# A change to a kernel

A Trainium2 kernel in raw Bass. Each change is traced through the code before it is run; then its result is given, and at the end why.

## The inputs

From the reference program:

~~~python
kernel_name = 'mk_gnn_preln_d4_gnn_r16_18b6f2'
~~~

The reference program's inputs, by name, type and shape:

~~~text
x: float32 [3125, 128]
src: int32 [100000]
dst: int32 [100000]
edge_attr_16: float32 [100000, 16]
edge_type_8: int32 [100000]
edge_weight: float32 [100000]
L0_gnn_W: float32 [128, 128]
L0_gnn_att_src: float32 [8, 16]
L0_gnn_att_dst: float32 [8, 16]
L0_gnn_bias: float32 [128]
L0_gnn_gamma: float32 [128]
L0_gnn_beta: float32 [128]
L1_gnn_comp1: float32 [8, 8]
L1_gnn_V1: float32 [8, 128, 128]
L1_gnn_bias1: float32 [128]
L1_gnn_comp2: float32 [8, 8]
L1_gnn_V2: float32 [8, 128, 128]
L1_gnn_bias2: float32 [128]
L2_gnn_Wq: float32 [128, 512]
L2_gnn_bq: float32 [512]
L2_gnn_Wk: float32 [128, 512]
L2_gnn_bk: float32 [512]
L2_gnn_Wv: float32 [128, 512]
L2_gnn_bv: float32 [512]
L2_gnn_Wskip: float32 [128, 128]
L2_gnn_bskip: float32 [128]
L2_gnn_Wbeta: float32 [384]
L2_gnn_gn_weight: float32 [128]
L2_gnn_gn_bias: float32 [128]
L2_gnn_gn_mean_scale: float32 [128]
L3_gnn_ee_w1: float32 [16, 128]
L3_gnn_ee_b1: float32 [128]
L3_gnn_ee_g1: float32 [128]
L3_gnn_ee_bb1: float32 [128]
L3_gnn_ee_w2: float32 [128, 128]
L3_gnn_ee_b2: float32 [128]
L3_gnn_mlp_w1: float32 [128, 128]
L3_gnn_mlp_b1: float32 [128]
L3_gnn_mlp_g1: float32 [128]
L3_gnn_mlp_bb1: float32 [128]
L3_gnn_mlp_w2: float32 [128, 128]
L3_gnn_mlp_b2: float32 [128]
L3_gnn_mlp_g2: float32 [128]
L3_gnn_mlp_bb2: float32 [128]
~~~

## The kernel

This version passes the check below. Parts that the changes do not touch are left out, as marked.

~~~python
import functools
from contextlib import ExitStack
import concourse.bass as bass
from concourse import mybir
F32 = mybir.dt.float32
I32 = mybir.dt.int32
ALU = mybir.AluOpType
ACT = mybir.ActivationFunctionType
AX_X = mybir.AxisListType.X
P = 128
N = 3125
E = 100000
D = 128
NT = -(-N // P)
# ... lines 15 to 17 left out
ST = -(-E // SUPER)
SS = 416
K = 2 * SS
SETS = K // 8
NQ = 4
JB = 104
assert ST + NT - 1 <= SS and SS == 4 * JB and SETS % NQ == 0
# ... lines 25 to 33 left out
PR = PC * PB
assert NB + TN - 1 <= PR and PR % 4 == 0
# ... lines 36 to 42 stand in the diff
        def sb(name, shape, dt=F32):
            return ctx.enter_context(nc.sbuf_tensor(name, shape, dt))
# ... lines 45 to 56 left out
        X = sb("X", [P, NW])
        H = sb("H", [P, NW])
        HT = sb("HT", [P, NP])
        idx_a = sb("idx_a", [P, PR], I32)
        idx_b = sb("idx_b", [P, PR], I32)
        idx_src, idx_row = idx_a[:, 0:K], idx_b[:, 0:2 * ST]
        idx_pair, npair = idx_a[:, 0:PR], idx_b[0:1, 0:PR]
        idx_last = idx_a[:, 0:2 * ST]
        drel = sb("drel", [P, K])
        wgt = sb("wgt", [P, K])
        pair_e = sb("pair_e", [P, PC], I32)
        pair_base = sb("pair_base", [P, PC])
        ntile = sb("ntile", [1, SS], I32)
        estep = sb("estep", [1, SS], I32)
        extra = sb("extra", [P, 1216])
        att = sb("att", [P, K * 8])
        ident = sb("ident", [P, P])
# ... lines 74 to 79 stand in the diff
        PS = ctx.enter_context(nc.psum_tensor("PS", [P, 4096], F32))
        drel_rows = dram("drel_rows", [SS, SUPER])
        key_rows = dram("key_rows", [SS, SUPER])
        src_rows = dram("src_rows", [SS, SUPER])
        n_rows = dram("n_rows", [4, JB], I32)
        e_rows = dram("e_rows", [4, JB], I32)
# ... lines 86 to 93 left out
        pair_n = dram("pair_n", [PC, PB], I32)
# ... lines 95 to 97 left out
        edge_sum = dram("edge_sum", [P, NW])
        rel_w = dram("rel_w", [2, P, R_REL * D])
        EW = small[0:17, 0:D]
        asb, node, away = extra[:, 0:D], extra[:, D:D + NT], extra[:, D + 32:D + 32 + NT]
        DIST = [extra[:, 192 + 512 * i:704 + 512 * i] for i in range(2)]
# ... lines 103 to 105 left out
        def v3(ap, n=D):
# ... lines 107 to 112 stand in the diff
            return eng.dma_start(dst, src.partition_broadcast(P))
# ... lines 114 to 135 left out
        def stage_norm(name, table=False, then=None, beside=None):
# ... lines 137 to 140 left out
            sq, es = A[:, N0 + 128:N0 + 128 + NW], A[:, N0 + 128 + NW:N0 + 128 + 2 * NW]
# ... lines 142 to 229 left out
        def node_sum(pe, src, dst, s_in, s_out):
            for g, (first, last) in enumerate(GROUPS):
                pe.wait_ge(s_in, g + 1)
                for a in range(first, last):
# ... lines 234 to 236 left out
        def stage_begin():
# ... lines 238 to 241 left out
            iota_i = A[:, 0:P].bitcast(I32)
            pidx_i = A[:, P:P + 1].bitcast(I32)
            j_i = A[:, 132:136].bitcast(I32)
            s_i = A[0:1, 144:144 + ST].bitcast(I32)
            last_i = A[0:1, 544:544 + ST].bitcast(I32)
# ... lines 247 to 250 left out
            e_i, n_i = A[:, 2176:2180].bitcast(I32), A[:, 2180:2184].bitcast(I32)
            tile_i, sidx_f = A[0:1, 2200:2200 + ST].bitcast(I32), A[0:1, 2600:2600 + ST]
# ... lines 253 to 256 left out
            s_w, s_mm, s_ev, s_st, s_tab, s_ad = (sem("g0_" + x) for x in ("w", "mm", "ev", "st", "tab", "ad"))
            o = 12288
            mu, lvar, std = A[:, o:o + NT], A[:, o + 32:o + 32 + NT], A[:, o + 64:o + 64 + NT]
            sq = A[:, o + 128:o + 128 + NW]
            o += 128 + NW
            tab = A[:, o:o + NT * 136].rearrange("p (t f) -> p t f", f=136)
            o += NT * 136 + 8
# ... lines 264 to 271 stand in the diff
                    sp.dma_start(last_i, t["dst"][:, SUPER - 1:SUPER].rearrange("s o -> o s"),
# ... lines 273 to 275 left out
                    sp.dma_start(X[0:NLAST, (NT - 1) * D:NW], node_view(t["x"], False)).then_inc(s_x, 16)
# ... lines 277 to 300 left out
                def _(pool):
                    nc.gpsimd.iota(iota_i, [[1, P]], base=0, channel_multiplier=0)
# ... lines 303 to 306 left out
                    nc.gpsimd.affine_select(out=ident[:], in_=ones[:], compare_op=ALU.is_equal, fill=0.0, base=0,
# ... lines 308 to 311 left out
                    for n, name in enumerate(("dst", "src", "weight")):
                        for b in range(4):
                            o = raw[n][0:JB, b * SUPER:(b + 1) * SUPER]
                            pool.indirect_dma_start(
                                out=o if name == "weight" else o.bitcast(I32), out_offset=None, in_=t[name],
# ... lines 317 to 336 left out
                def _(dve):
                    ch = Chain("c_setup", dve)
                    dve.memset(X[:, (NT - 1) * D:NW], 0.0).then_inc(s_zero, 1)
# ... lines 340 to 345 stand in the diff
                    ch(dve.tensor_scalar(node, iota_row[:, 0:NT], float(P), pidx[:, 0:1], ALU.mult, ALU.add))
# ... lines 347 to 350 left out
                    ch(dve.tensor_scalar(key, key, float(NT - 1), None, ALU.min))
# ... lines 352 to 358 left out
                    ch(dve.tensor_scalar(nf, nf, float(NT - 1), None, ALU.min))
                    ch(dve.tensor_scalar(oob, ej, float(ST), 1.0e6, ALU.is_ge, ALU.mult))
                    ch(dve.tensor_scalar(ej, ej, float(ST - 1), None, ALU.min))
                    dve.tensor_copy(e_i, ej)
                    ch(dve.scalar_tensor_tensor(base, nf, float(P), oob, ALU.mult, ALU.add))
# ... lines 364 to 381 left out
                    dve.tensor_copy(sl[3][0:JB, :], raw[0][0:JB, :].bitcast(I32))
                    ch(dve.tensor_copy(sl[1][0:JB, :], raw[1][0:JB, :].bitcast(I32)))
# ... lines 384 to 393 left out
                    for i, dst in enumerate((drel, idx_src, wgt)):
# ... lines 395 to 400 left out
                    ch(dve.tensor_reduce(ad.rearrange("p (t h) -> p t h", h=8),
                                         dsts.rearrange("p (t h c) -> p t h c", t=NT, c=16), AX_X, ALU.add))
                @block.tensor
                def _(pe):
# ... lines 405 to 411 left out
                    for i, src in enumerate((sl[0], sl[1], raw[2])):
                        for g in range(2):
                            pe.wait_ge(s_ev, min(2 * i + g + 1, 7))
                            for b in range(4):
                                o = (2 * i + g) * 512 + b * JB
                                ins = nc.tensor.transpose(PS[:, o:o + JB],
                                                          src[0:JB, b * SUPER + g * P:b * SUPER + (g + 1) * P],
# ... lines 419 to 425 stand in the diff
            RG, GROUPS_N, W, WY = plain.RG, -(-ST // 4), 2 * D + 1, D + 1
            ACC = A[:, 0:NT * W]
# ... lines 428 to 430 left out
            Y = [A[:, o + 8 * WY * i:o + 8 * WY * (i + 1)].rearrange("p (k f) -> p k f", f=WY) for i in range(2)]
# ... lines 432 to 438 stand in the diff
            stage_sems.extend(full)
# ... lines 440 to 443 left out
            with nc.Block() as block:
# ... lines 445 to 481 left out
                def _(act):
# ... lines 483 to 485 left out
                    for s in range(SETS):
# ... lines 487 to 492 left out
                                                       PS[:, b:b + 512].rearrange("p (k f) -> p k f", f=D), ACT.Relu)
# ... lines 494 to 500 stand in the diff
                def _(pe):
# ... lines 502 to 519 left out
                    for s in range(SETS):
# ... lines 521 to 529 left out
                        for u, e in enumerate(at):
# ... lines 531 to 533 left out
                            for g in range(2):
                                k = 2 * u + g
                                nc.tensor.matmul(PS[:, b:b + D], MW[s % 2][:, k * P:(k + 1) * P],
# ... lines 537 to 543 stand in the diff
                def _(dve):
                    ch = Chain("s2_c", dve)
# ... lines 546 to 552 left out
                    ch(dve.memset(ACC, 0.0))
                    ahead.vector(dve)
                    turns.vector(dve)
                    def onehots(s):
                        if s >= 2:
# ... lines 558 to 565 stand in the diff
                        if s + 1 < SETS:
                            onehots(s + 1)
# ... lines 568 to 571 left out
                        for u, n in enumerate(tiles):
                            ss = 4 * s + u
                            dve.wait_ge(sum_done, ss + 1)
                            for v, (lo, hi) in enumerate(((0, W // 2), (W // 2, W))):
                                if ss or v:
                                    dve.wait_ge(add_done, 2 * ss + v)
                                a = ACC[:, bass.ds(n * W + lo, hi - lo)]
                                dve.tensor_tensor(a, a, PS[:, u * 512 + lo:u * 512 + hi], ALU.add).then_inc(add_done, 1)
            return ACC
        def stage_gat(ad, aside):
            LAG, RG = 8, 12
            CH = SETS // 4
            RS, W = 4, 136
            B7 = PS[:, 3584:4096]
            EXP = [PS[:, 2560 + 512 * i:2816 + 512 * i] for i in range(2)]
            G = A[:, 256:256 + RG * 1088]
# ... lines 588 to 596 stand in the diff
            EX = [att[:, 2560 + 256 * i:2816 + 256 * i] for i in range(2)]
            XS, SC, DX = (att[:, 3072 + 256 * i:3328 + 256 * i] for i in range(3))
            RST = att[:, 3840:4097]
            KEY = [att[:, 4104 + 128 * i:4232 + 128 * i] for i in range(2)]
            FM, LM = att[:, 4360:4488], att[:, 4488:4616]
            pq, f8 = att[:, 4616:4620], att[:, 4624:4632]
            e1 = [att[:, 4640 + 64 * i:4704 + 64 * i] for i in range(2)]
            o = 4768
            T33, L33, R33 = (att[0:2, o + 136 * i:o + 136 * i + 132] for i in range(3))
            o += 408
            F32_, LB, RB, PV, QV = (att[0:2, o + 128 * i:o + 128 * (i + 1)] for i in range(5))
            o += 640
            OH, BD = att[0:2, o:o + 128], att[0:2, o + 128:o + 136]
            mx, dd, fx = (att[0:2, o + 136 + 4 * i:o + 140 + 4 * i] for i in range(3))
            delta = att[0:2, o + 148:o + 150]
            r0 = att[0:2, o + 152:o + 152 + CH]
            assert o + 200 <= 6080
            NS, QUADS = 4, SETS // 8
            SEL = [H[:, 512 * i:512 * (i + 1)] for i in range(NS)]
            SRC = [H[:, 2048 + 512 * i:2560 + 512 * i] for i in range(2)]
            ROWS_T, WS = att[:, 6080:6592], idx_b[:, 0:P].bitcast(F32)
            BANK = PS[:, 2048:2560]
            quad_src = src_rows.rearrange("(m u v) e -> m u v e", u=4, v=8)
            s_src = [sem(f"f_src{q}") for q in range(2)]
# ... lines 621 to 627 stand in the diff
            (mt_done, s_ab, mm_done, read_done, e_done, t1_done, x_done, mask_done, f_done, t2_done, r_done, d_ready,
# ... lines 629 to 647 left out
            with nc.Block() as block:
                @block.sync
                def _(sp):
# ... lines 651 to 663 left out
                    sp.dma_start(kf, slots[:, 0:1].rearrange("c o -> o c").to_broadcast([2, K]),
                                 allow_slow_non_contiguous=True).then_inc(s_row, 16)
                    sp.dma_start(kl, slots[:, P - 1:P].rearrange("c o -> o c").to_broadcast([2, K]),
# ... lines 667 to 691 left out
                    sp.dma_start(X[0:NLAST, (NT - 1) * D:NW], node_view(t["x"], False)).then_inc(s_keep, 16)
# ... lines 693 to 706 left out
                def _(act):
# ... lines 708 to 722 left out
                    def distance(j):
# ... lines 724 to 728 left out
                        nc.scalar.activation(DIST[j % 2], SRC[q % 2], ACT.Abs, bias=away[:, c:c + 1]
                                             ).then_inc(dist_done, 1)
                    def select(j):
# ... lines 732 to 735 left out
                        nc.scalar.activation(SEL[i % NS], DIST[j % 2], ACT.Relu, bias=ones[:, 0:1], scale=-1.0
# ... lines 737 to 787 left out
                def _(dve):
                    ch = Chain("f_c", dve)
                    relation = aside.vector(dve)
                    dve.memset(ACC, 0.0).then_inc(add_done, 1)
                    def flags():
                        dve.wait_ge(s_row, 48)
                        ch(dve.memset(cont[:, 0:1], -BIG))
                        ch(dve.tensor_tensor(cont[:, 1:K], kf[:, 1:K], kl[:, 0:K - 1], ALU.not_equal))
                        ch(dve.tensor_scalar(cont[:, 1:K], cont[:, 1:K], -BIG, None, ALU.mult))
                        ch(dve.tensor_tensor(kl, kf, kl, ALU.not_equal))
                        ch(dve.tensor_scalar(kl, kl, -BIG, None, ALU.mult))
                        ch(dve.tensor_tensor(back[:, 0:K - 1], cont[:, 1:K], kl[:, 0:K - 1], ALU.add))
                        ch(dve.memset(back.rearrange("p (c j) -> p c j", j=32)[:, :, 31:32], -BIG))
                        ch(dve.tensor_tensor(link, cont, kl, ALU.add))
# ... lines 802 to 824 left out
                    def chain(c):
# ... lines 826 to 829 left out
                        dve.tensor_copy(l3[:, :, 1:33], bc_mid(link[:, sl], 4))
                        dve.tensor_copy(b3, bc_mid(back[:, sl], 4))
                        dve.tensor_scalar(OH, iota_row[0:2, :], r0[:, c:c + 1], None, ALU.is_equal)
# ... lines 833 to 859 left out
                    def rescale(c):
                        n = dve.value_load(ntile[0:1, 16 * c:16 * c + 1], min_val=0, max_val=NT - 1)
                        a = ACC[:, bass.ds(n * W, W)].rearrange("p (h c) -> p h c", c=17)
                        dve.wait_ge(add_done, 16 * c + 1)
                        ch(dve.scalar_tensor_tensor(a, bc_in(f8, 17), 1.0, a, ALU.add, ALU.mult))
                    def add_up(s):
# ... lines 866 to 868 left out
                        for u, n in enumerate(tiles):
# ... lines 870 to 872 left out
                            a, b = ACC[:, bass.ds(n * W, W)], (ss % RS) * 512
                            dve.tensor_tensor(a, a, PS[:, b:b + W], ALU.add).then_inc(add_done, 1)
                    def weigh(s):
# ... lines 876 to 883 stand in the diff
                        dve.wait_ge(full[s % RG], landed_count(s))
# ... lines 885 to 889 left out
                    def select(q, c):
# ... lines 891 to 895 left out
                        dve.tensor_scalar(SEL[i % NS], SRC[q % 2], node[:, c:c + 1], None, ALU.is_equal
# ... lines 897 to 939 left out
                def _(pe):
                    def score_products(s):
# ... lines 942 to 948 left out
                        for k in range(8):
                            ins = nc.tensor.matmul(B7[:, k * 8:k * 8 + 8], MT[s % 2][:, k * P:(k + 1) * P],
                                                   ad[:, bass.ds(tiles[k // 2] * 8, 8)], start=True, stop=True)
# ... lines 952 to 980 left out
                    def sums(s, half):
                        for u in range(2 * half, 2 * half + 2):
                            ss = 4 * s + u
                            if ss >= RS:
                                pe.wait_ge(add_done, ss - RS + 2)
# ... lines 986 to 992 stand in the diff
                    def pick(q, c):
# ... lines 994 to 1024 left out
                                turn(s // 8 + 1)
            return ACC
# ... lines 1027 to 1035 stand in the diff
            s_first, s_pos, m_done, sum_done = (sem(name + x) for x in ("_first", "_pos", "_m", "_s"))
            with nc.Block() as block:
                @block.sync
                def _(sp):
                    sp.dma_start(v3(first), bias.unsqueeze(0).unsqueeze(0).to_broadcast([P, 4, D])).then_inc(s_first, 16)
# ... lines 1041 to 1059 left out
                def _(dve):
# ... lines 1061 to 1064 left out
                    for s in range(SETS):
                        if s in parts:
                            parts[s]()
                        if s == RM:
                            turns.vector(dve)
                        m = M[s % RM]
                        if s >= RM:
# ... lines 1072 to 1079 stand in the diff
                    parts = aside.tensor(pe)
                    turns.tensor(pe)
                    pe.wait_ge(s_first, 16)
                    for b in range(7):
                        nc.tensor.matmul(PS[:, b * 512:(b + 1) * 512], ident[:], first, start=True, stop=True)
                    pe.wait_ge(s_pos, 1)
                    for s in range(SETS):
# ... lines 1087 to 1094 left out
                            pe.wait_ge(full[s % RG], 128 * (s // RG) + 16 * min(8, 2 * ST - 8 * s))
                        for u, (n, e) in enumerate(zip(tiles, at)):
# ... lines 1097 to 1103 stand in the diff
        def stage_last_sum(name, table):
            RG, RM, NS, GROUPS_N, QUADS = 16, 4, 8, -(-ST // 4), ST // 16
            G = A[:, 0:RG * 1024]
            o = RG * 1024
            SEL = [A[:, o + 512 * i:o + 512 * (i + 1)] for i in range(NS)]
            o += 512 * NS
# ... lines 1110 to 1119 stand in the diff
            s_src = [sem(f"{name}_src{q}") for q in range(2)]
# ... lines 1121 to 1129 left out
            with nc.Block() as block:
# ... lines 1131 to 1151 left out
                def _(act):
                    def distance(j):
# ... lines 1154 to 1158 left out
                        nc.scalar.activation(DIST[j % 2], SRC[q % 2], ACT.Abs, bias=away[:, c:c + 1]
                                             ).then_inc(dist_done, 1)
                    def select(j):
# ... lines 1162 to 1165 left out
                        nc.scalar.activation(SEL[i % NS], DIST[j % 2], ACT.Relu, bias=ones[:, 0:1], scale=-1.0
# ... lines 1167 to 1188 left out
                def _(dve):
                    dve.memset(zeros, 0.0).then_inc(s_zero, 1)
                    dve.tensor_scalar(pos, estep[:], 4 * RG - 1, None, ALU.bitwise_and).then_inc(s_pos, 1)
                    def select(q, c):
# ... lines 1193 to 1197 left out
                        dve.tensor_scalar(SEL[i % NS], SRC[q % 2], node[:, c:c + 1], None, ALU.is_equal
# ... lines 1199 to 1201 left out
                    for s in range(SETS):
# ... lines 1203 to 1205 left out
                        m = M[s % RM]
# ... lines 1207 to 1214 stand in the diff
                    def pick(q, c):
# ... lines 1216 to 1230 left out
                    for b in range(7):
                        nc.tensor.matmul(PS[:, b * 512:(b + 1) * 512], ident[:], zeros, start=True, stop=True)
# ... lines 1233 to 1236 left out
                    for s in range(SETS):
# ... lines 1238 to 1248 left out
                        for u, (n, e) in enumerate(zip(tiles, at)):
# ... lines 1250 to 1256 stand in the diff
        def bn_vector(dve, ch, Z, gamma, beta, v, mean_scale=None, by_group=None):
# ... lines 1258 to 1292 left out
        def stage_gat_end(ACC):
            s_w = sem("g1_w")
            bn = bn_sems("g1")
            a4 = ACC.rearrange("p (t h c) -> p t h c", t=NT, h=8)
            Z, SQ = A[:, 0:NW], A[:, NW:2 * NW]
            rd = A[:, 2 * NW:2 * NW + NT * 8]
            o = 2 * NW + 256
# ... lines 1300 to 1329 left out
        class PlainRows:
            RG = 16
            def __init__(self, name, wr, groups, base, load):
                self.GROUPS, self.BLOCKS, self.base, self.load = groups, 8 * groups, base, load
                self.full = [lasting_sem(f"{name}_g{q}") for q in range(self.RG)]
                self.wr = wr
                self.idx = small[:, 128:128 + self.BLOCKS].bitcast(I32)
                self.typ = small[:, 160:160 + self.BLOCKS]
                self.s_ix, self.s_tab = sem(name + "_ix"), sem(name + "_tab")
            def loads(self, sp):
                if self.load:
                    sp.dma_start(self.idx, t["src_t"][:, 0:self.BLOCKS]).then_inc(self.s_ix, 16)
            def store(self, sp, s_h):
                sp.wait_ge(s_h, 7)
                sp.dma_start(tab_x.rearrange("(t p) f -> p t f", p=P), v3(H[:])).then_inc(self.s_tab, 16)
            def gpsimd(self, pool):
                if self.load:
                    pool.wait_ge(self.s_ix, 16)
                pool.wait_ge(self.s_tab, 16)
                for c in range(self.BLOCKS):
                    pool.indirect_dma_start(
                        out=A[:, self.base + c * D:self.base + (c + 1) * D], out_offset=None, in_=tab_x,
                        in_offset=bass.IndirectOffsetOnAxis(ap=self.idx[:, c:c + 1], axis=0)
                    ).then_inc(self.full[c // 8], 16)
        class PlainTurns:
# ... lines 1355 to 1408 left out
            def masks(self, dve):
                m3 = self.mask.rearrange("p (b r) -> p b r", r=R_REL)
                dve.tensor_tensor(m3, bc_in(self.plain.typ, R_REL), bc_mid(iota_row[:, 0:R_REL], self.plain.BLOCKS),
                                  ALU.is_equal).then_inc(self.s_mask, 1)
# ... lines 1413 to 1428 left out
        class RelRows:
            def __init__(self, plain=None):
                self.s_ix = sem("rr_ix")
                self.typ = att[:, 0:2 * ST].bitcast(I32)
# ... lines 1433 to 1436 left out
            def vector(self, dve):
# ... lines 1438 to 1440 left out
                dve.scalar_tensor_tensor(idx_row, idx_row, float(R_REL), self.typ, ALU.mult, ALU.add)
# ... lines 1442 to 1528 left out
        class EdgeSum:
            def __init__(self, name, ACC):
                self.s_t, self.s_te, self.s_mm, self.s_out, self.s_x, self.s_b, self.s_s = (
                    sem(name + x) for x in ("_t", "_te", "_mm", "_out", "_x", "_b", "_s"))
                self.a3 = ACC.rearrange("p (t f) -> p t f", f=257)
                o = TN4 * 129 + 28
                self.ft = A[:, o:o + NW]
                self.sum = att[:, 1024:1024 + NW]
                self.degree = att[:, 1024 + NW:1024 + NW + NT]
# ... lines 1538 to 1566 left out
            def vector_last(self, dve, first, last):
                for a in range(first, last):
# ... lines 1569 to 1571 left out
                    ins.then_inc(self.s_s, 1)
        class QueryWeights:
# ... lines 1574 to 1580 stand in the diff
                self.src = HT[0:PB, 528:528 + PC * P]
# ... lines 1582 to 1615 left out
            def scalar(self, act):
                scale = -(float(D) ** -0.5)
# ... lines 1618 to 1629 left out
        class PairGathers:
            RG, W, AHEAD = 12, 129, 6
            def __init__(self):
                o = TN4 * self.W
                self.G = A[:, o:o + self.RG * 4 * self.W]
                self.ahead_end = o + self.AHEAD * 4 * self.W
                self.full = [lasting_sem(f"a_g{q}") for q in range(self.RG)]
            def gather(self, pool, g):
                for u in range(4):
                    o = ((g % self.RG) * 4 + u) * self.W
# ... lines 1640 to 1643 left out
        class Queries:
            def __init__(self, edges, pairs):
# ... lines 1646 to 1650 left out
                assert pairs.ahead_end <= o
                self.u = [A[:, o + 2048 * j:o + 2048 * (j + 1)] for j in range(4)]
                self.m, self.v, self.b, self.beta = QUERY_M
# ... lines 1654 to 1733 left out
        def stage_attention(pairs):
            NG, RG, RU, W = PR // 4, pairs.RG, 6, pairs.W
            ACC = A[:, 0:TN4 * W]
            o = TN4 * W
            G = pairs.G
            o += RG * 4 * W
# ... lines 1740 to 1746 left out
            T = [A[:, o + 4 * W * i:o + 4 * W * (i + 1)].rearrange("p (u e) -> p u e", e=W) for i in range(2)]
            o += 8 * W
            nf, hot = att[:, 4096:4096 + PR], att[0:TN, 5120:5120 + PR]
            assert o <= ARENA
            reset, cp = att[:, 0:2 * PR], att[:, 2 * PR:3 * PR]
            r2 = reset.rearrange("p (j v) -> p j v", v=2)
            o = 3 * PR
            rm = [att[:, o + 8 * i:o + 8 * (i + 1)] for i in range(4)]
            rr = [att[:, o + 32 + 8 * i:o + 40 + 8 * i] for i in range(4)]
            dd = [att[:, o + 64 + 4 * i:o + 68 + 4 * i] for i in range(4)]
            ff = [att[:, o + 80 + 4 * i:o + 84 + 4 * i] for i in range(8)]
            ct = att[0:TN, o + 128:o + 256]
            ni = att[:, o + 256:o + 257].bitcast(I32)
            nb = att[:, o + 257:o + 258]
# ... lines 1761 to 1764 left out
            (s_nf, s_ct, s_hot, s_cp, s_cpe, s_one, s_nb, turn_done, xt_done, score_done, mask_done, t_done, d_done,
             p_done, f_done, back_done, pb_done, sum_done, acc_done) = (sem("a_" + x) for x in (
                 "nf", "ct", "hot", "cp", "cpe", "one", "nb", "tn", "xt", "sc", "mk", "t", "d", "p", "f", "bk", "pb",
                 "sum", "acc"))
            rows = pair_d.rearrange("j e -> (j e)").unsqueeze(0)
            with nc.Block() as block:
# ... lines 1771 to 1795 left out
                def _(pe):
# ... lines 1797 to 1802 left out
                    def turn(g):
# ... lines 1804 to 1806 left out
                        for u in range(4):
                            o, b = ((g % RG) * 4 + u) * W, (g % 2) * 512 + u * P
# ... lines 1809 to 1891 left out
                def _(dve):
                    ch = Chain("a_c", dve)
                    dve.memset(G.rearrange("p (k f) -> p k f", f=W)[:, :, D:W], 1.0).then_inc(s_one, 1)
# ... lines 1895 to 1904 left out
                    dve.tensor_scalar(hot, nf[0:TN, :], pidx[0:TN, 0:1], None, ALU.is_equal).then_inc(s_hot, 1)
# ... lines 1906 to 2103 left out
        class PairPlan:
            def __init__(self):
                self.s_ld, self.s_key, self.s_kb, self.s_n, self.s_st = (
                    sem("pp_" + x) for x in ("ld", "key", "kb", "n", "st"))
                self.last = H[0:1, 800:800 + NB].bitcast(I32)
# ... lines 2109 to 2113 left out
                self.n_i = HT[0:PB, o + 4 * PC:o + 5 * PC].bitcast(I32)
# ... lines 2115 to 2127 left out
            def vector(self, dve):
                ch = Chain("pp_c", dve)
                def keys():
# ... lines 2131 to 2135 left out
                    ch(dve.tensor_scalar(self.key, self.key, float(TN - 1), None, ALU.min))
                    dve.tensor_tensor(self.key, self.key, self.step, ALU.add).then_inc(self.s_key, 1)
                def counts():
                    dve.wait_ge(self.s_kb, 32)
                    ch(dve.tensor_scalar(self.jf, iota_row[0:PB, 0:PC], float(PB), pidx[0:PB, 0:1], ALU.mult, ALU.add))
# ... lines 2141 to 2144 left out
                    ch(dve.tensor_scalar(self.nf, self.nf, float(TN - 1), None, ALU.min))
                    ch(dve.tensor_scalar(self.oob, self.ej, float(NB), 1.0e6, ALU.is_ge, ALU.mult))
                    ch(dve.tensor_scalar(self.ej, self.ej, float(NB - 1), None, ALU.min))
                    dve.tensor_copy(pair_e[0:PB, :], self.ej)
                    ch(dve.scalar_tensor_tensor(pair_base[0:PB, :], self.nf, float(TW), self.oob, ALU.mult, ALU.add))
                    dve.tensor_copy(self.n_i, self.nf).then_inc(self.s_n, 1)
                return {40: keys, 44: counts}
        class PairRows:
            def __init__(self):
                self.s_g, self.s_d, self.s_s, self.s_st = (sem("pr_" + x) for x in ("g", "d", "s", "st"))
                w = PC * P
                self.di, self.si = (A[0:PB, w * i:w * (i + 1)].bitcast(I32) for i in range(2))
# ... lines 2157 to 2179 left out
        class RelationWeights:
            def __init__(self, base):
                self.s_wl, self.s_wr, self.s_ws = (sem("e_" + x) for x in ("wl", "wr", "ws"))
                self.v = [A[:, base + 2112 * i:base + 2112 * i + 1024] for i in range(2)]
                self.wr = [A[:, base + 2112 * i + 1024:base + 2112 * i + 2048] for i in range(2)]
                self.cb = [A[:, base + 2112 * i + 2048:base + 2112 * i + 2112] for i in range(2)]
                assert base + 4224 <= ARENA
            def loads(self, sp):
                for i in range(2):
                    sp.dma_start(self.v[i].rearrange("i (b o) -> i b o", b=R_REL),
                                 t[f"L1_gnn_V{i + 1}"].rearrange("b i o -> i b o")).then_inc(self.s_wl, 16)
                    bcast_load(sp, self.cb[i], t[f"L1_gnn_comp{i + 1}"].rearrange("r b -> (r b)")).then_inc(self.s_wl, 16)
            def stores(self, sp):
                for i in range(2):
                    sp.wait_ge(self.s_wr, i + 1)
                    sp.dma_start(rel_w[i], self.wr[i]).then_inc(self.s_ws, 16)
                sp.wait_ge(self.s_ws, 32)
            def vector(self, dve):
                ch = Chain("e_relc", dve)
                def relation_weights(i, first, last):
                    dve.wait_ge(self.s_wl, 64)
                    for b in range(first, last):
                        for r in range(R_REL):
                            o, src = self.wr[i][:, r * D:(r + 1) * D], self.v[i][:, b * D:(b + 1) * D]
                            c = self.cb[i][:, r * R_REL + b:r * R_REL + b + 1]
                            if b == 0:
                                ins = dve.tensor_scalar(o, src, c, None, ALU.mult)
                            else:
                                ins = dve.scalar_tensor_tensor(o, src, c, o, ALU.mult, ALU.add)
                        if b < R_REL - 1:
                            ch(ins)
                    if last == R_REL:
                        ins.then_inc(self.s_wr, 1)
                return (lambda: relation_weights(0, 0, 4), lambda: relation_weights(0, 4, 8),
                        lambda: relation_weights(1, 0, 4), lambda: relation_weights(1, 4, 8))
        class EdgeStatistics:
            def __init__(self):
                (self.s_ld, self.s_cs, self.s_m, self.s_cen, self.s_gm, self.s_g, self.s_r, self.s_rc, self.s_t, self.s_tw, self.s_v,
                 self.s_var, self.s_std, self.s_row, self.s_row2) = (
                    sem("e_" + x) for x in ("ld", "cs", "m", "cen", "gm", "g", "r", "rc", "t", "tw", "v", "var", "std",
                                            "row", "row2"))
                self.at = A[0:EP, 16384:16384 + EQ * 16]
                B, o = att, 4096
                self.w1 = B[0:16, o:o + D]
                self.g1, self.bb1, self.b1 = (B[0:17, o + (2 + i) * D:o + (3 + i) * D] for i in range(3))
                self.mean = B[:, o + 640:o + 656]
                self.mcol = B[0:16, o + 656:o + 657]
                self.var, self.std = B[0:16, o + 768:o + 896], B[0:16, o + 896:o + 1024]
                self.row = B[0:1, o + 1024:o + 1152]
                self.gm, self.bm, self.selm = B[:, o + 1152:o + 1280], B[:, o + 1280:o + 1408], B[:, o + 1408:o + 1424]
                self.cov, self.tw = B[0:16, o + 1424:o + 1440], B[0:16, o + 1536:o + 1664]
                self.dm = B[0:16, o + 1664:o + 1680]
                self.cs = B[0:EP, o + 672:o + 688]
                self.ri, self.pi, self.fi = (B[:, o + 1792 + 128 * i:o + 1920 + 128 * i].bitcast(I32) for i in range(3))
                self.rf, self.pf, self.qf = (B[:, o + 2176 + 128 * i:o + 2304 + 128 * i] for i in range(3))
            def loads(self, sp):
                sp.dma_start(self.at, t["attr"].rearrange("(p q) f -> p (q f)", p=EP)).then_inc(self.s_ld, 16)
                sp.dma_start(self.w1, t["L3_gnn_ee_w1"]).then_inc(self.s_ld, 16)
                for d, n in ((self.g1, "g1"), (self.bb1, "bb1"), (self.b1, "b1")):
# ... lines 2239 to 2274 left out
            def vector(self, dve):
                ch = Chain("e_c", dve)
                mean, std, row, cov = self.mean, self.std, self.row, self.cov
                def masks():
                    ch(dve.tensor_copy(self.ri, iota_row[:]))
                    ch(dve.tensor_copy(self.pi, pidx[:, 0:1].to_broadcast([P, P])))
                    ch(dve.tensor_scalar(self.fi, self.pi, 15, None, ALU.bitwise_and))
                    dve.tensor_copy(self.qf, self.fi)
                    ch(dve.tensor_copy(self.rf, self.ri))
                    ch(dve.tensor_tensor(self.selm, self.qf[:, 0:16], self.rf[:, 0:16], ALU.is_equal))
                    ch(dve.tensor_scalar(self.ri, self.ri, 4, None, ALU.arith_shift_right))
                    ch(dve.tensor_scalar(self.pi, self.pi, 4, None, ALU.arith_shift_right))
                    dve.tensor_copy(self.pf, self.pi)
                    ch(dve.tensor_copy(self.rf, self.ri))
                    ch(dve.tensor_tensor(self.bm, self.pf, self.rf, ALU.is_equal))
# ... lines 2290 to 2320 left out
        def stage_mlp(Z):
            cols = [(512 * g, min(512 * g + 512, N)) for g in range(7)]
            Y, SQ = [A[:, NW * i:NW * (i + 1)] for i in (1, 2)], [A[:, NW * i:NW * (i + 1)] for i in (3, 4)]
            R = A[:, 5 * NW:6 * NW]
            o = 6 * NW
# ... lines 2326 to 2331 left out
            s_w, s_h, s_t, s_te, s_back, s_out, s_st = (sem("m_" + x) for x in ("w", "h", "t", "te", "back", "out", "st"))
            s_mm, s_y, s_mean, s_sq, s_var, s_std, s_sc, s_z = (
                [sem(f"m{i + 1}_{x}") for i in range(2)] for x in ("mm", "y", "mean", "sq", "var", "std", "sc", "z"))
            with nc.Block() as block:
                @block.sync
                def _(sp):
# ... lines 2338 to 2347 left out
                    sp.dma_start(node_view(out, False), Z[0:NLAST, (NT - 1) * D:NW]).then_inc(s_st, 16)
                    sp.wait_ge(s_st, 64)
                @block.tensor
                def _(pe):
# ... lines 2352 to 2357 left out
                    for g, (first, last) in enumerate(GROUPS):
                        pe.wait_ge(s_z[1], g + 1)
                        for a in range(first, last):
# ... lines 2361 to 2385 left out
                def _(dve):
# ... lines 2387 to 2404 left out
                    for g, (first, last) in enumerate(GROUPS):
                        dve.wait_ge(s_back, g + 1)
                        n, c = (NLAST if g == 6 else P), slice(first * D, last * D)
# ... lines 2408 to 2418 stand in the diff
        end_stage()
        plain = PlainRows("p2", PLAIN_W, 3, PLAIN_AT, False)
        stage_rel_end("b1", RelTable("r2", 1, 16384, PairRows(), plain=plain))
        end_stage()
        ACC = stage_edges(tab_rel, EW, QueryWeights(), plain)
        end_stage()
        edges = EdgeSum("b2", ACC)
# ... lines 2426 to 2428 left out
        ACC = stage_attention(pairs)
        end_stage()
        stage_transformer_end(ACC)
# ... lines 2432 to 2436 left out
        stage_mlp(A[:, 0:NW])
# ... lines 2438 to 2471 left out
~~~

## The check

Each version is built for the chip and then run in the instruction-level simulator with its race detector on. The run must end, and the outputs must be finite and agree with the reference within bounds. A version can fail by a data race, a semaphore race, a deadlock, NaN or inf, wrong values, a read of memory that it has not written, or a refusal by the build. The simulator fills memory that was never written with NaN and refuses most reads of bytes that still belong to an earlier tile. The race detector takes semaphore waits and drains, with what follows from them, as order. Queue order serves between TensorE's matmuls and transposes, except in the row-tile case below; on another engine it does not order a compute instruction's write after an earlier compute instruction's read, whatever the distance. It also counts as data races, when nothing orders them, two engines on one PSUM bank and 32-partition quadrant, reads included; two matmuls from different row tiles of one tiling mode into one bank and quadrant; and two Pool instructions in which different Q7 cores both read or both write the same 16 partitions, the cores being counted from each operand's start partition. A wait on an engine's compute instruction covers its earlier compute instructions. Most reads of SBUF or PSUM bytes last written under another tensor's name are refused, padding included.

## Change 1, to the kernel above

~~~diff
--- before.py
+++ after.py
@@ -36,7 +36,7 @@
 GATHERS = -(-ST // 4)
 FAR, FLOOR = 2.0 ** 60, 2.0 ** 58
 NW = NT * D
-ARENA = 30720
+ARENA = 30612
 def build(nc, t, out):
     ctx = ExitStack()
     with ctx:
@@ -74,6 +74,8 @@
         ones = sb("ones", [P, P])
         lastmask = sb("lastmask", [P, P])
         iota_row = sb("iota_row", [P, P])
+        iota_odd = sb("iota_odd", [P, 132])
+        iota_129 = iota_odd[:].rearrange("p (j i) -> p j i", i=44)[:, :, 0:43]
         pidx = sb("pidx", [P, 1])
         small = sb("small", [P, 192])
         A = sb("arena", [P, ARENA])
@@ -107,6 +109,11 @@
             return ap.rearrange("p (t f) -> p t f", f=n)
         def bc_in(ap, n):
             return ap.unsqueeze(len(ap.shape)).to_broadcast(list(ap.shape) + [n])
+        BW = P + 1
+        def onehot(dve, m, k, *scalars):
+            return dve.tensor_scalar(m[:, k * BW:(k + 1) * BW], iota_129, *scalars)
+        def block_of(m, k):
+            return m[:, k * BW:k * BW + P]
         def bc_mid(ap, n):
             return ap.unsqueeze(1).to_broadcast([ap.shape[0], n, ap.shape[1]])
         def bcast_load(eng, dst, src):
@@ -264,8 +271,8 @@
             w, adb = A[:, o:o + D], A[:, o + 2 * D:o + 3 * D]
             o += 3 * D
             srcs, dsts = A[:, o:o + NW], A[:, o + NW:o + 2 * NW]
-            assert o + 2 * NW <= 30464
-            ad = A[:, 30464:30464 + NT * 8]
+            assert o + 2 * NW <= 30356
+            ad = A[:, 30356:30356 + NT * 8]
             with nc.Block() as block:
                 @block.sync
                 def _(sp):
@@ -340,6 +347,8 @@
                     dve.memset(ones[:], 1.0).then_inc(s_const, 1)
                     dve.wait_ge(s_iota, 1)
                     dve.tensor_copy(iota_row[:], iota_i)
+                    for j in range(3):
+                        dve.tensor_scalar(iota_odd[:, 44 * j:44 * j + 43], iota_i[:, 0:43], float(43 * j), None, ALU.add)
                     dve.tensor_copy(jf, j_i)
                     dve.tensor_copy(sidx_f, s_i)
                     ch(dve.tensor_copy(pidx[:], pidx_i))
@@ -419,7 +428,7 @@
                                                           ident[0:JB, 0:JB])
                             ins.then_inc(s_tp, 1)
             return ad
-        QUERY_M = att[:, 5128:5640], att[:, 5640:5644], att[:, 5644:5648], att[0:4, 5648:5649]
+        QUERY_M = att[:, 5160:5672], att[:, 5672:5676], att[:, 5676:5680], att[0:4, 5680:5681]
         EDGE_W = [A[:, 30104 + D * i:30104 + D * (i + 1)] for i in range(3)]
         PLAIN_AT, PLAIN_W = 6432, A[:, 29000:30024]
         def stage_edges(table, edge_w, ahead, plain):
@@ -432,7 +441,8 @@
             o += 16 * WY
             GE = A[:, o:o + NQ * 1024]
             assert o + NQ * 1024 <= 29000
-            M, MW = ([att[:, 2048 * j + 1024 * i:2048 * j + 1024 * (i + 1)] for i in range(2)] for j in range(2))
+            M = [att[:, 8 * BW * i:8 * BW * (i + 1)] for i in range(2)]
+            MW = [att[:, 16 * BW + 1024 * i:16 * BW + 1024 * (i + 1)] for i in range(2)]
             pos, need = HT[0:1, 0:SS].bitcast(I32), HT[0:1, SS:SS + SETS].bitcast(I32)
             turns = PlainTurns("s2_pl", plain, 1560)
             full = plain.full
@@ -494,7 +504,7 @@
                         ins.then_inc(r_done, 1)
                         act.wait_ge(m_done, s + 1)
                         for k in range(8):
-                            ins = nc.scalar.activation(MW[s % 2][:, k * P:(k + 1) * P], M[s % 2][:, k * P:(k + 1) * P],
+                            ins = nc.scalar.activation(MW[s % 2][:, k * P:(k + 1) * P], block_of(M[s % 2], k),
                                                        ACT.Copy, scale=wgt[:, 8 * s + k:8 * s + k + 1])
                         ins.then_inc(w_done, 1)
                 @block.tensor
@@ -537,7 +547,7 @@
                                                  G[:, bass.ds(e * (2 * D) + g * D, D)], start=(g == 0), stop=(g == 1))
                             for g in range(2):
                                 k = 2 * u + g
-                                ins = nc.tensor.matmul(PS[:, b + D:b + W], M[s % 2][:, k * P:(k + 1) * P],
+                                ins = nc.tensor.matmul(PS[:, b + D:b + W], block_of(M[s % 2], k),
                                                        Y[s % 2][:, k, :], start=(g == 0), stop=(g == 1))
                             ins.then_inc(sum_done, 1)
                 @block.vector
@@ -558,8 +568,7 @@
                             dve.wait_ge(sum_done, 4 * (s - 1))
                         for k in range(8):
                             c = 8 * s + k
-                            ins = dve.tensor_scalar(M[s % 2][:, k * P:(k + 1) * P], iota_row[:], drel[:, c:c + 1], None,
-                                                    ALU.is_equal)
+                            ins = onehot(dve, M[s % 2], k, drel[:, c:c + 1], None, ALU.is_equal)
                         ins.then_inc(m_done, 1)
                     onehots(0)
                     for s in range(SETS):
@@ -588,9 +597,10 @@
             o = 256 + RG * 1088
             DB = [A[:, o + 1024 * i:o + 1024 * (i + 1)] for i in range(2)]
             MT = [A[:, o + 2048 + 1024 * i:o + 3072 + 1024 * i] for i in range(2)]
-            M = [A[:, o + 4096 + 1024 * i:o + 5120 + 1024 * i] for i in range(2)]
-            ACC = A[:, o + 6144:o + 6144 + NT * W]
-            o += 6144 + NT * W
+            M = [A[:, o + 4096 + 8 * BW * i:o + 4096 + 8 * BW * (i + 1)] for i in range(2)]
+            o += 4096 + 16 * BW
+            ACC = A[:, o:o + NT * W]
+            o += NT * W
             assert o <= 24576
             Y = [att[:, 1088 * i:1088 * (i + 1)].rearrange("p (k h c) -> p k h c", k=8, h=8) for i in range(2)]
             E = [HT[:, 2560 + 256 * i:2816 + 256 * i] for i in range(2)]
@@ -621,7 +631,7 @@
             dist_done, sel_act, sel_dve, pick_done, rows_done, turned, freed, made, s_ws, s_keep = (
                 sem("f_" + x) for x in ("dist", "sela", "seld", "pick", "rows", "turned", "freed", "made", "ws", "keep"))
             kf, kl, cont = (HT[0:2, K * i:K * (i + 1)] for i in range(3))
-            link, back = A[0:2, 28800:28800 + K], A[0:2, 29632:29632 + K]
+            link, back = A[0:2, 28692:28692 + K], A[0:2, 29524:29524 + K]
             full = [sem(f"f_g{q}") for q in range(RG)]
             s_db = [sem(f"f_db{q}") for q in range(2)]
             s_kd = [sem(f"f_kd{q}") for q in range(2)]
@@ -876,8 +886,7 @@
                         if s >= 2:
                             dve.wait_ge(sum_done, 4 * (s - 1))
                         for k in range(8):
-                            ins = dve.tensor_scalar(M[s % 2][:, k * P:(k + 1) * P], iota_row[:],
-                                                    drel[:, 8 * s + k:8 * s + k + 1], None, ALU.is_equal)
+                            ins = onehot(dve, M[s % 2], k, drel[:, 8 * s + k:8 * s + k + 1], None, ALU.is_equal)
                         ins.then_inc(m_done, 1)
                         c, q = s // 4, s % 4
                         dve.wait_ge(w_done, c + 1)
@@ -986,7 +995,7 @@
                             b = (ss % RS) * 512
                             for g in range(2):
                                 k = 2 * u + g
-                                ins = nc.tensor.matmul(PS[:, b:b + W], M[s % 2][:, k * P:(k + 1) * P],
+                                ins = nc.tensor.matmul(PS[:, b:b + W], block_of(M[s % 2], k),
                                                        Y[s % 2][:, k, :, :].rearrange("p h c -> p (h c)"),
                                                        start=(g == 0), stop=(g == 1))
                             ins.then_inc(sum_done, 1)
@@ -1027,9 +1036,9 @@
         def stage_sum(name, table, bias, aside, plan, plain):
             RG, RM, GROUPS_N = plain.RG, 4, -(-ST // 4)
             G = A[:, 0:RG * 1024]
-            M = [att[:, 1024 * i:1024 * (i + 1)] for i in range(RM)]
+            M = [att[:, 8 * BW * i:8 * BW * (i + 1)] for i in range(RM)]
             pos = HT[0:1, 2368:2368 + SS].bitcast(I32)
-            first = A[:, 30208:30720]
+            first = A[:, 30100:30612]
             turns = PlainTurns(name + "_pl", plain, 0)
             full = plain.full
             stage_sems.extend(full)
@@ -1072,8 +1081,7 @@
                             dve.wait_ge(sum_done, s - RM + 1)
                         for k in range(8):
                             c = s * 8 + k
-                            ins = dve.tensor_scalar(m[:, k * P:(k + 1) * P], iota_row[:], drel[:, c:c + 1],
-                                                    wgt[:, c:c + 1], ALU.is_equal, ALU.mult)
+                            ins = onehot(dve, m, k, drel[:, c:c + 1], wgt[:, c:c + 1], ALU.is_equal, ALU.mult)
                         ins.then_inc(m_done, 1)
                 @block.tensor
                 def _(pe):
@@ -1097,7 +1105,7 @@
                             acc = PS[:, bass.ds(n * D, D)]
                             for g in range(2):
                                 k = 2 * u + g
-                                ins = nc.tensor.matmul(acc, M[s % RM][:, k * P:(k + 1) * P],
+                                ins = nc.tensor.matmul(acc, block_of(M[s % RM], k),
                                                        G[:, bass.ds(e * (2 * D) + g * D, D)],
                                                        start=False, stop=True, skip_group_check=True)
                         ins.then_inc(sum_done, 1)
@@ -1110,10 +1118,10 @@
             SRC = [A[:, o + 512 * i:o + 512 * (i + 1)].bitcast(I32) for i in range(2)]
             o += 1024
             ROWS_T = A[:, o:o + 512]
-            zeros = A[:, 30208:30720]
+            zeros = A[:, 30100:30612]
             assert o + 512 <= 30208
             BANK = PS[:, 3584:4096]
-            M = [att[:, 1024 * i:1024 * (i + 1)] for i in range(RM)]
+            M = [att[:, 8 * BW * i:8 * BW * (i + 1)] for i in range(RM)]
             pos = HT[0:1, 2368:2368 + SS].bitcast(I32)
             last_src = t["src"][0:16 * QUADS].rearrange("(q u v) e -> q u v e", u=4, v=4)
             full = [sem(f"{name}_g{q}") for q in range(RG)]
@@ -1207,8 +1215,7 @@
                         if s >= RM:
                             dve.wait_ge(sum_done, s - RM + 1)
                         for k in range(8):
-                            ins = dve.tensor_scalar(m[:, k * P:(k + 1) * P], iota_row[:],
-                                                    drel[:, s * 8 + k:s * 8 + k + 1], None, ALU.is_equal)
+                            ins = onehot(dve, m, k, drel[:, s * 8 + k:s * 8 + k + 1], None, ALU.is_equal)
                         ins.then_inc(m_done, 1)
                 @block.tensor
                 def _(pe):
@@ -1250,7 +1257,7 @@
                             acc = PS[:, bass.ds(n * D, D)]
                             for g in range(2):
                                 k = 2 * u + g
-                                ins = nc.tensor.matmul(acc, M[s % RM][:, k * P:(k + 1) * P],
+                                ins = nc.tensor.matmul(acc, block_of(M[s % RM], k),
                                                        G[:, bass.ds(e * (2 * D) + g * D, D)],
                                                        start=False, stop=True, skip_group_check=True)
                         ins.then_inc(sum_done, 1)
@@ -1574,7 +1581,7 @@
             def __init__(self):
                 self.s_w, self.s_sr, self.s_pr, self.s_b7, self.s_b7e = (
                     sem("qw_" + x) for x in ("w", "sr", "pr", "b7", "b7e"))
-                o = 4096
+                o = 16 * BW + 2048
                 self.wq, self.wk, self.bq = att[:, o:o + 512], att[:, o + 512:o + 1028], att[:, o + 1028:o + 1032]
                 self.m, self.v, self.b, self.beta = QUERY_M
                 self.prod = HT[:, 1552:1556]
@@ -2408,11 +2415,11 @@
                         dve.tensor_tensor(Z[0:n, c], PS[0:n, c], X[0:n, c], ALU.add).then_inc(s_out, 1)
         ad = stage_begin()
         end_stage()
-        ACC = stage_gat(ad, RelationWeights(24576))
+        ACC = stage_gat(ad, RelationWeights(24468))
         end_stage()
         stage_gat_end(ACC)
         end_stage()
-        plain = PlainRows("p1", A[:, 29184:30208], 4, 0, True)
+        plain = PlainRows("p1", A[:, 29076:30100], 4, 0, True)
         stage_norm("n1", then=RelTable("r1", 0, 16384, ahead=RelRows(plain), plain=plain))
         end_stage()
         stage_sum("s1", tab_rel, t["L1_gnn_bias1"], EdgeStatistics(), PairPlan(), plain)
~~~

### Trace

1. Hunks in order.
- ARENA goes from 30720 to 30612 columns.
- `iota_odd` [128,132] is added, with view `iota_129` of shape [128,3,43].
- Helpers `BW = 129`, `onehot` and `block_of` are added.
- `ad` moves to A 30356.
- DVE gains three `tensor_scalar` writes of `iota_odd` in the setup stage.
- QUERY_M moves by 32.
- stage_edges: M at pitch 129, MW after it, the ACT copy and PE reads by `block_of`.
- stage_gat: M and ACC in the arena; `link`, `back` and RelationWeights move down 108.
- stage_sum: M in att at pitch 129; `first` moves to 30100.
- stage_last_sum: the same for M and `zeros`.
- QueryWeights: `o = 16 * BW + 2048`.
- RelationWeights base is 24468, and p1's `wr` is A[29076:30100].

2. Is `iota_odd` fully written where it is read? The writes are columns 44j to 44j+42 for j = 0, 1, 2: 0..42, 44..86, 88..130. The view splits 132 into 3 rows of 44 and takes 0:43 of each, so exactly those columns are read, with values 0..128. The source `iota_i[:, 0:43]` follows `dve.wait_ge(s_iota, 1)`. The three writes stand before `ch(dve.tensor_copy(pidx[:], pidx_i))`, and a wait on that copy covers them. Columns 43, 87 and 131 are never read.

3. Is the one-hot instruction legal? The output is 129 contiguous fp32 columns and the input is 3 runs of 43, so both have 129 elements per partition, in SBUF. Outermost dims 129 and 3 are odd and unequal, which by the Trainium skill's VectorE conditions keeps the instruction out of the 2-port mode; that looks like the purpose. The builder's view of differing shapes is not shown and nothing printed refuses it. Column 128 of each block is written and never used, because `block_of` takes 128 columns.

4. SBUF total: A shrinks by 108 words and `iota_odd` adds 132, a net 24 words or 96 bytes per partition. PR, PC and lines 45 to 56 are left out, so the total cannot be formed.

5. stage_gat arena. G starts at 256 and 12*1088 = 13056, so o = 13312; DB and MT end at 17408; M is 2*1032 = 2064, ending 19472; ACC is 25*136 = 3400, ending 22872, below 24576. RelationWeights spans 24468 to 28692; `link` 28692 to 29524; `back` 29524 to 30356; `ad` 30356 to 30556, below 30612. These meet without overlap. In setup, o reaches 19408 and o + 6400 = 25808, under 30356.

6. stage_edges att. M is 0 to 2064, MW 2064 to 4112. QueryWeights o = 2064 + 2048 = 4112: wq to 4624, wk to 5140, bq to 5144. QUERY_M begins at 5160 and ends at 5681, under 6656. The 32 columns of growth were passed on to both neighbours here.

7. stage_sum att. RM = 4, so M spans 4*1032 = 4128 columns, where it was 4096. M[3] is att[:, 3096:4128], all 128 partitions. Block 7 of M[3] starts at 3096 + 903 = 3999 and its write ends at 4128. Who lives above 4096 in this stage? The call is `stage_sum("s1", ..., EdgeStatistics(), PairPlan(), plain)`, and EdgeStatistics has `B, o = att, 4096` and `self.w1 = B[0:16, o:o + D]`, that is att[0:16, 4096:4224]. No hunk moves this. Overlap: partitions 0..15, columns 4096..4127, being one-hot columns 97..127 of block 7 plus the pad column.

8. Is there an order between them? `loads` issues `sp.dma_start(self.w1, t["L3_gnn_ee_w1"]).then_inc(self.s_ld, 16)`. On DVE, s = 0, 1, 2, 3 pass without any `sum_done` wait, since `if s >= RM` is false; the one-hots of s = 3 write M[3], 128 bytes per partition of it on w1. The printed wait inside that loop is none for these trips; only an unseen part in `parts[s]` could wait on `s_ld`. The `masks` part that is printed does not wait on `s_ld`. So the DMA write of w1 and the DVE write at s = 3 hit the same bytes with no printed order. PE's reads of M[3] block 7 also meet the DMA write.

9. Could a left-out wait on `s_ld` before s = 3 rescue it? It would order the first pair. DVE then writes one-hots over 32 columns of w1 at s = 3, 7, 11 and so on up to 103, as SETS = 104. The statistics need w1 after means and covariance; readers would get 0 or a `wgt` value in those columns, giving wrong edge weights, and such reads off DVE would race with the next rewrite of M[3] unless DVE's waits cover them. Neither branch gives a correct run unless w1 is wholly consumed before s = 3. The covariance needs the attr load, matmuls and several handoffs first; those lines are left out.

10. stage_sum arena. `self.at` is A[0:EP, 16384:16384 + EQ*16]. EP and EQ are left out; with 100000 rows and EP = 125, EQ*16 = 12800 and `at` would end at 29184, precisely the old start of p1's `wr`. The new `wr` starts at 29076, so 108 columns would overlap the attr load. This second suspicion stays open on the unseen constants. `first` at 30100 to 30612 abuts `wr` and fits.

11. stage_last_sum: ROWS_T begins at 21504 and ends at 22016, below `zeros` at 30100. M ends at 4128 in att; no printed neighbour of that stage lies there.

12. Weighing: the overlap of step 7 is certain in addresses. Its first meeting is the w1 DMA against the DVE one-hot write of s = 3, unordered in the printed lines, which the race detector is expected to report before any comparison of outputs. Wrong values are the fallback if an unseen wait orders the load.

Verdict before the run: it fails with a data race (chance of passing: 4 in 100).

### Result

The version failed with a data race.

~~~text
RaceCondition: Single-core race (core 0)
READ(arena) without proper synchronization with prior op WRITE(arena) that updates e_ld to 16, but this READ only waited on e_ld >= 0 since its last clear or decrement (1041 increments before that are not counted). The prior op is SDMA packets on HWDGE queue of SP (qSPDynamicHW) engines 0,1,2,3,4 (#281 on engine 0).
Prior Instruction I-23970 :  SP DMACopy out=[dt.float32@arena_set+16384:[[30612, 125], [1, 12800]]] in=[dt.float32@in_attr_set:[[12800, 125], [1, 12800]]] queue=qSPDynamicHW mode=Copy oob_is_err=True cce_op=AluOpType.bypass single_packet=False ant_dge_precooked=True  update:S[e_ld]+=16
Current Instruction I-27842 :  PE Matmult wait:S[s1_pl_xt]>=1 out=[dt.float32@PS_set:[[4096, 128], [1, 512]]] in=[dt.float32@arena_set+29076:[[30612, 128], [1, 512]], dt.float32@HT_set+256:[[3200, 128], [1, 128]]] start_tensor_calc=True stop_tensor_calc=True tile_size=(128, 128) tile_position=(0, 0) 
~~~

## Trying a fix

Step 10's suspicion holds: the prior DMA's 12800 columns from 16384 end at 29184; the current PE read starts at 29076. Restoring `wr` there needs 512 columns elsewhere for `first`; `DIST[0]` is likely idle. Step 7's overlap goes too, `w1` taking its empty neighbour.

~~~diff
--- before.py
+++ after.py
@@ -1039,5 +1039,5 @@
             M = [att[:, 8 * BW * i:8 * BW * (i + 1)] for i in range(RM)]
             pos = HT[0:1, 2368:2368 + SS].bitcast(I32)
-            first = A[:, 30100:30612]
+            first = DIST[0]
             turns = PlainTurns(name + "_pl", plain, 0)
             full = plain.full
@@ -2228,5 +2228,5 @@
                 self.at = A[0:EP, 16384:16384 + EQ * 16]
                 B, o = att, 4096
-                self.w1 = B[0:16, o:o + D]
+                self.w1 = B[0:16, o + D:o + 2 * D]
                 self.g1, self.bb1, self.b1 = (B[0:17, o + (2 + i) * D:o + (3 + i) * D] for i in range(3))
                 self.mean = B[:, o + 640:o + 656]
@@ -2420,5 +2420,5 @@
         stage_gat_end(ACC)
         end_stage()
-        plain = PlainRows("p1", A[:, 29076:30100], 4, 0, True)
+        plain = PlainRows("p1", A[:, 29184:30208], 4, 0, True)
         stage_norm("n1", then=RelTable("r1", 0, 16384, ahead=RelRows(plain), plain=plain))
         end_stage()
~~~

The attr load ends where `wr` now starts, and `wr` ends at 30208, inside 30612. `first` takes 512 columns of `extra`, which the printed lines use only in the two stages with `distance`. `w1` moves to 4224 to 4352, above the one-hots' end at 4128 and below `g1`. No tensor grows. A left-out user of either place, or a later stage's layout around the moved `QUERY_M`, could still fail; passing is more likely. Chance of passing: 76 in 100.

The patched version passed the check.

The run confirms that the three moves together pass; none was tested alone, and the patched version was not run on a chip. It cures the fault by separating addresses and adds no order. It gives up the slide of `wr` and the arena place of `first`. That `DIST[0]` and the new place of `w1` are idle in left-out lines was assumed. If the forecast's "only in the two stages" means all of `extra`, it is false: `stage_begin` writes `node` there.

## Why change 1 failed

The check's text decides: accesses by different engines to the same SBUF bytes, at least one of them a write, need order from semaphore waits or drains, or from what follows from them. Before the change these lines had no such order and needed none, because `wr` began exactly where `at` ended. A chip is exposed too: the Trainium skill's architecture page calls unsynchronised concurrent access to the same memory a real hazard, and attribute data landing first would replace weights the matmul needs. That outcome was not run.

The trace in hindsight. The trace reached the outcome by a wrong cause. Step 10 held the real one but left it open on "unseen constants". The printed code forced them, taking `attr` as E = 100000 rows of 16: the largest divisor within 128 partitions is 125, and the next smaller, 100, needs 16000 columns, past ARENA.

False is step 12's forecast for the w1 DMA and the one-hot write of s = 3, "which the race detector is expected to report before any comparison of outputs". The detector reported another pair. Step 6 also miscounts "The 32 columns of growth": M in stage_edges grows by 16, from 2048 to 2064, and QueryWeights moves by 16 while QUERY_M moves by 32.

Step 7's overlap at att 4096 to 4127 recounts correctly, but no run reported it. The patched version removes it by moving `w1` alone to 4224. Step 8's missing order rested on left-out lines.

To carry over. When a change shrinks a hand-laid arena and slides some slices down, compute the end of every tile that did not move and is live in the same stage, deriving unseen sizes from the tensor's shape and the partition limit, before ranking another overlap first.
